# Edge indexing: node-tile boundary counts split between the Vector and Scalar engines, with the wait for the mask store moved into the next phase

A Trainium2 kernel in raw Bass, reviewed for correctness before it was run.

## The reference

~~~python
import numpy as np
import jax
import jax.numpy as jnp
def _softmax(x, axis=-1):
    return jax.nn.softmax(x, axis=axis)
def _gelu(x):
    return jax.nn.gelu(x, approximate=True)
def _silu(x):
    return jax.nn.silu(x)
def _sigmoid(x):
    return jax.nn.sigmoid(x)
def _layernorm(x, axis=-1, eps=1e-05):
    m = jnp.mean(x, axis=axis, keepdims=True)
    v = jnp.var(x, axis=axis, keepdims=True)
    return (x - m) / jnp.sqrt(v + eps)
def _scatter_add(tgt, idx, src, axis=0):
    return tgt.at[idx].add(src)
def _segment_sum(src, seg, n):
    return jax.ops.segment_sum(src, seg, n)
kernel_name = 'mk_gps_d1_gnn_r8_7c1fde'
def setup_inputs(seed: int=0):
    np.random.seed(seed)
    _w = jnp.asarray
    def _rec_inputs():
        import jax
        import jax.numpy as jnp
        _gk = jax.random.key(seed)
        x = -6.415e-05 + 1 * jax.random.normal(jax.random.fold_in(_gk, 1), (2500, 512), jnp.float32)
        src = jax.random.randint(jax.random.fold_in(_gk, 2), (40000,), 0, 2500, jnp.int32)
        dst = jnp.minimum((2500 * jax.random.uniform(jax.random.fold_in(_gk, 3), (40000,)) ** 2.0).astype(jnp.int32), 19999)
        _o = jnp.argsort(dst, stable=True)
        src = src[_o]
        dst = dst[_o]
        edge_type_10 = jax.random.randint(jax.random.fold_in(_gk, 12), (40000,), 0, 10, jnp.int32)
        edge_weight = 0.000747931 + 0.998196 * jax.random.normal(jax.random.fold_in(_gk, 13), (40000,), jnp.float32)
        return (x, src, dst, edge_type_10, edge_weight)
    x, src, dst, edge_type_10, edge_weight = _rec_inputs()
    def _L0_gnn_setup():
        import jax, jax.numpy as jnp
        import numpy as np
        N, E, H, D, C, L = (2500, 40000, 8, 64, 512, 2)
        def layer_norm(x, g, b, eps=1e-05):
            mu = x.mean(-1, keepdims=True)
            var = ((x - mu) ** 2).mean(-1, keepdims=True)
            return (x - mu) / jnp.sqrt(var + eps) * g + b
        key = jax.random.key(seed)
        ks = jax.random.split(key, 14)
        s = 0.02
        x = jax.random.normal(ks[0], (N, C), jnp.float32)
        edge_index = jax.random.randint(ks[1], (2, E), 0, N, jnp.int32)
        edge_type = jax.random.randint(ks[2], (E,), 0, 10, jnp.int32)
        edge_repre = jax.random.normal(ks[3], (E,), jnp.float32)
        Wq = jax.random.normal(ks[4], (L, C, C), jnp.float32) * s
        Wk = jax.random.normal(ks[5], (L, C, C), jnp.float32) * s
        Wv = jax.random.normal(ks[6], (L, C, C), jnp.float32) * s
        Ws = jax.random.normal(ks[7], (L, C, C), jnp.float32) * s
        bq = jnp.zeros((L, C), jnp.float32)
        bk = jnp.zeros((L, C), jnp.float32)
        bv = jnp.zeros((L, C), jnp.float32)
        bs = jnp.zeros((L, C), jnp.float32)
        W1 = jax.random.normal(ks[8], (C, 2 * C), jnp.float32) * s
        b1 = jnp.zeros((2 * C,), jnp.float32)
        W2 = jax.random.normal(ks[9], (2 * C, C), jnp.float32) * s
        b2 = jnp.zeros((C,), jnp.float32)
        ln_g = jnp.ones((C,), jnp.float32)
        ln_b = jnp.zeros((C,), jnp.float32)
        return {'x': x, 'edge_index': edge_index, 'edge_type': edge_type, 'edge_repre': edge_repre, 'Wq': Wq, 'bq': bq, 'Wk': Wk, 'bk': bk, 'Wv': Wv, 'bv': bv, 'Ws': Ws, 'bs': bs, 'W1': W1, 'b1': b1, 'W2': W2, 'b2': b2, 'ln_g': ln_g, 'ln_b': ln_b}
    _L0_gnn_all = _L0_gnn_setup()
    _L0_gnn_in = {k: v for k, v in _L0_gnn_all.items() if k in ('Wq', 'bq', 'Wk', 'bk', 'Wv', 'bv', 'Ws', 'bs', 'W1', 'b1', 'W2', 'b2', 'ln_g', 'ln_b')}
    del _L0_gnn_all
    def _L0_mix_setup():
        import jax, jax.numpy as jnp
        import numpy as np
        DIM = 512
        HEADS = 8
        DIM_HEAD = 64
        SLICE = 32
        INNER = HEADS * DIM_HEAD
        key = jax.random.key(seed)
        ks = jax.random.split(key, 8)
        B, N = (8, 1024)
        s = 0.02
        return {'x': jax.random.normal(ks[0], (B, N, DIM), dtype=jnp.float32), 'W_in': jax.random.normal(ks[1], (DIM, INNER), dtype=jnp.float32) * s, 'b_in': jnp.zeros((INNER,), dtype=jnp.float32), 'Wq': jax.random.normal(ks[2], (DIM_HEAD, SLICE), dtype=jnp.float32) * s, 'Wk': jax.random.normal(ks[3], (DIM_HEAD, SLICE), dtype=jnp.float32) * s, 'Wv': jax.random.normal(ks[4], (DIM_HEAD, DIM_HEAD), dtype=jnp.float32) * s, 'W_out': jax.random.normal(ks[5], (INNER, DIM), dtype=jnp.float32) * s, 'b_out': jnp.zeros((DIM,), dtype=jnp.float32)}
    _L0_mix_all = _L0_mix_setup()
    _L0_mix_in = {k: v for k, v in _L0_mix_all.items() if k in ('W_in', 'b_in', 'Wq', 'Wk', 'Wv', 'W_out', 'b_out')}
    del _L0_mix_all
    def _L0_ffn_setup():
        import jax, jax.numpy as jnp
        import numpy as np
        DIM = 512
        FFN_DIM = 1408
        GROUP = 128
        EPS = 1e-05
        def _quantize_weight(w, group_size):
            o, i = w.shape
            wg = w.reshape(o, i // group_size, group_size)
            scale = jnp.mean(jnp.abs(wg), axis=-1, keepdims=True) + EPS
            wq = jnp.clip(jnp.round(wg / scale), -1.0, 1.0) * scale
            return wq.reshape(o, i)
        def _bitlinear(x, w, group_size=GROUP):
            wq = w + jax.lax.stop_gradient(_quantize_weight(w, group_size) - w)
            return jnp.einsum('bsd,fd->bsf', x, wq)
        key = jax.random.key(seed)
        k_x, k_g, k_u, k_d = jax.random.split(key, 4)
        x = jax.random.normal(k_x, (8, 512, DIM), dtype=jnp.float32)
        sd_in = 1.0 / np.sqrt(DIM)
        sd_ffn = 1.0 / np.sqrt(FFN_DIM)
        w_gate = jax.random.normal(k_g, (FFN_DIM, DIM), dtype=jnp.float32) * sd_in
        w_up = jax.random.normal(k_u, (FFN_DIM, DIM), dtype=jnp.float32) * sd_in
        w_down = jax.random.normal(k_d, (DIM, FFN_DIM), dtype=jnp.float32) * sd_ffn
        return {'x': x, 'w_gate': w_gate, 'w_up': w_up, 'w_down': w_down}
    _L0_ffn_all = _L0_ffn_setup()
    _L0_ffn_in = {k: v for k, v in _L0_ffn_all.items() if k in ('w_gate', 'w_up', 'w_down')}
    del _L0_ffn_all
    return {'x': x, 'src': src, 'dst': dst, 'edge_type_10': edge_type_10, 'edge_weight': edge_weight, 'L0_gnn_Wq': _L0_gnn_in['Wq'], 'L0_gnn_bq': _L0_gnn_in['bq'], 'L0_gnn_Wk': _L0_gnn_in['Wk'], 'L0_gnn_bk': _L0_gnn_in['bk'], 'L0_gnn_Wv': _L0_gnn_in['Wv'], 'L0_gnn_bv': _L0_gnn_in['bv'], 'L0_gnn_Ws': _L0_gnn_in['Ws'], 'L0_gnn_bs': _L0_gnn_in['bs'], 'L0_gnn_W1': _L0_gnn_in['W1'], 'L0_gnn_b1': _L0_gnn_in['b1'], 'L0_gnn_W2': _L0_gnn_in['W2'], 'L0_gnn_b2': _L0_gnn_in['b2'], 'L0_gnn_ln_g': _L0_gnn_in['ln_g'], 'L0_gnn_ln_b': _L0_gnn_in['ln_b'], 'L0_mix_W_in': _L0_mix_in['W_in'], 'L0_mix_b_in': _L0_mix_in['b_in'], 'L0_mix_Wq': _L0_mix_in['Wq'], 'L0_mix_Wk': _L0_mix_in['Wk'], 'L0_mix_Wv': _L0_mix_in['Wv'], 'L0_mix_W_out': _L0_mix_in['W_out'], 'L0_mix_b_out': _L0_mix_in['b_out'], 'L0_ffn_w_gate': _L0_ffn_in['w_gate'], 'L0_ffn_w_up': _L0_ffn_in['w_up'], 'L0_ffn_w_down': _L0_ffn_in['w_down']}
def reference(x, src, dst, edge_type_10, edge_weight, L0_gnn_Wq, L0_gnn_bq, L0_gnn_Wk, L0_gnn_bk, L0_gnn_Wv, L0_gnn_bv, L0_gnn_Ws, L0_gnn_bs, L0_gnn_W1, L0_gnn_b1, L0_gnn_W2, L0_gnn_b2, L0_gnn_ln_g, L0_gnn_ln_b, L0_mix_W_in, L0_mix_b_in, L0_mix_Wq, L0_mix_Wk, L0_mix_Wv, L0_mix_W_out, L0_mix_b_out, L0_ffn_w_gate, L0_ffn_w_up, L0_ffn_w_down):
    import jax
    import jax.numpy as jnp
    def _L0_gnn_ref(x, edge_index, edge_type, edge_repre, Wq, bq, Wk, bk, Wv, bv, Ws, bs, W1, b1, W2, b2, ln_g, ln_b):
        import jax, jax.numpy as jnp
        import numpy as np
        N, E, H, D, C, L = (2500, 40000, 8, 64, 512, 2)
        def layer_norm(x, g, b, eps=1e-05):
            mu = x.mean(-1, keepdims=True)
            var = ((x - mu) ** 2).mean(-1, keepdims=True)
            return (x - mu) / jnp.sqrt(var + eps) * g + b
        src, dst = (edge_index[0], edge_index[1])
        enc = x
        scale = 1.0 / jnp.sqrt(jnp.float32(D))
        for l in range(L):
            q = (x @ Wq[l] + bq[l]).reshape(N, H, D)
            k = (x @ Wk[l] + bk[l]).reshape(N, H, D)
            v = (x @ Wv[l] + bv[l]).reshape(N, H, D)
            a = (q[dst] * k[src]).sum(-1) * scale
            amax = jax.ops.segment_max(a, dst, num_segments=N)
            amax = jnp.where(jnp.isfinite(amax), amax, 0.0)
            e = jnp.exp(a - amax[dst])
            denom = jax.ops.segment_sum(e, dst, num_segments=N)
            alpha = e / (denom[dst] + 1e-16)
            agg = jax.ops.segment_sum(alpha[:, :, None] * v[src], dst, num_segments=N).reshape(N, C)
            x = agg + (x @ Ws[l] + bs[l]) + enc
        x = layer_norm(x, ln_g, ln_b)
        x = jax.nn.relu(x @ W1 + b1) @ W2 + b2 + x
        x = layer_norm(x, ln_g, ln_b)
        return x + enc
    def _L0_mix_ref(x, W_in, b_in, Wq, Wk, Wv, W_out, b_out):
        import jax, jax.numpy as jnp
        import numpy as np
        DIM = 512
        HEADS = 8
        DIM_HEAD = 64
        SLICE = 32
        INNER = HEADS * DIM_HEAD
        B, N, C = x.shape
        x_mid = (x @ W_in + b_in).reshape(B, N, HEADS, DIM_HEAD).transpose(0, 2, 1, 3)
        q = x_mid @ Wq
        k = x_mid @ Wk
        v = x_mid @ Wv
        q = jax.nn.softmax(q, axis=-1)
        k = jax.nn.softmax(k, axis=-2)
        kv = jnp.einsum('bhns,bhnc->bhsc', k, v)
        qkv = jnp.einsum('bhns,bhsc->bhnc', q, kv)
        qkv = qkv.transpose(0, 2, 1, 3).reshape(B, N, INNER)
        return qkv @ W_out + b_out
    def _L0_ffn_ref(x, w_gate, w_up, w_down):
        import jax, jax.numpy as jnp
        import numpy as np
        DIM = 512
        FFN_DIM = 1408
        GROUP = 128
        EPS = 1e-05
        def _quantize_weight(w, group_size):
            o, i = w.shape
            wg = w.reshape(o, i // group_size, group_size)
            scale = jnp.mean(jnp.abs(wg), axis=-1, keepdims=True) + EPS
            wq = jnp.clip(jnp.round(wg / scale), -1.0, 1.0) * scale
            return wq.reshape(o, i)
        def _bitlinear(x, w, group_size=GROUP):
            wq = w + jax.lax.stop_gradient(_quantize_weight(w, group_size) - w)
            return jnp.einsum('bsd,fd->bsf', x, wq)
        gate = _bitlinear(x, w_gate)
        up = _bitlinear(x, w_up)
        h = jax.nn.silu(gate) * up
        return _bitlinear(h, w_down)
    edge_index = jnp.stack([src, dst])
    xn = _layernorm(x, axis=-1)
    x = x + _L0_gnn_ref(xn, edge_index, edge_type_10, edge_weight, L0_gnn_Wq, L0_gnn_bq, L0_gnn_Wk, L0_gnn_bk, L0_gnn_Wv, L0_gnn_bv, L0_gnn_Ws, L0_gnn_bs, L0_gnn_W1, L0_gnn_b1, L0_gnn_W2, L0_gnn_b2, L0_gnn_ln_g, L0_gnn_ln_b) + _L0_mix_ref(xn[None], L0_mix_W_in, L0_mix_b_in, L0_mix_Wq, L0_mix_Wk, L0_mix_Wv, L0_mix_W_out, L0_mix_b_out)[0]
    x = x + _L0_ffn_ref(_layernorm(x, axis=-1)[None], L0_ffn_w_gate, L0_ffn_w_up, L0_ffn_w_down)[0]
    return x
_drawn_inputs = setup_inputs
def setup_inputs(seed=0):
    import zlib
    import numpy as np
    out = dict(_drawn_inputs(seed))
    spreads = {'L0_gnn_bq': (0.0, 2.0),
     'L0_gnn_bk': (0.0, 2.0),
     'L0_gnn_bv': (0.0, 0.658),
     'L0_gnn_bs': (0.0, 0.672),
     'L0_gnn_b1': (0.0, 1.833),
     'L0_gnn_b2': (0.0, 0.796),
     'L0_gnn_ln_g': (1.0, 0.2),
     'L0_gnn_ln_b': (0.0, 0.392),
     'L0_mix_b_in': (0.0, 0.8),
     'L0_mix_b_out': (0.0, 0.76)}
    factors = {'L0_gnn_Wq': 4.442,
     'L0_gnn_Wk': 4.323,
     'L0_mix_W_in': 8.0,
     'L0_mix_Wq': 8.0,
     'L0_mix_Wk': 8.0,
     'L0_mix_Wv': 8.0,
     'L0_mix_W_out': 8.0,
     'L0_gnn_W1': 2.992,
     'L0_ffn_w_gate': 3.365,
     'L0_ffn_w_up': 3.164,
     'L0_ffn_w_down': 3.167}
    for name, (base, spread) in spreads.items():
        noise = np.random.default_rng([zlib.crc32(name.encode()), seed]).standard_normal(out[name].shape)
        drawn = base * np.exp(spread * noise) if base else spread * noise
        out[name] = jnp.asarray(drawn.astype(out[name].dtype))
    for name, factor in factors.items():
        out[name] = (out[name] * factor).astype(out[name].dtype)
    return out
~~~

## The kernel before

This version passed the check below.

Parts that the change does not touch are left out, as marked.

~~~python
from contextlib import ExitStack
import concourse.bass as bass
from concourse import mybir
P = 128
N = 2500
C = 512
KC = C // P
H = 8
D = C // H
E = 40000
LAYERS = 2
NT = -(-N // P)
NP = NT * P
LAST = N - (NT - 1) * P
ET = -(-E // P)
EK = -(-ET // P)
CH = 16
G = -(-(ET + NT - 1) // CH)
SLOTS = CH * G
RUN = G * P
USED = ET + NT - 1
U = 16
TURNS = SLOTS // U
GN = 4
GROUPS = NT // GN
NODES = GN * P
NEG = -1e30
EPS = 1e-5
F1 = 2 * C
FFN = 1408
FK = FFN // P
SL = 32
NB = 28
NV = 48
K_FIRST = NB - ET % NB
V_FIRST = NV
AW = C + H
MASKS = 3 * RUN + 2
# ... lines 39 to 42 left out
ALU = mybir.AluOpType
ACT = mybir.ActivationFunctionType
AX = mybir.AxisListType
class Memory:
# ... lines 47 to 53 left out
    def sb(self, name, shape, dt=F32):
        return self.stack.enter_context(self.nc.sbuf_tensor(f"{self.prefix}_{name}", shape, dt))
    def ps(self, name, shape, dt=F32):
        return self.stack.enter_context(self.nc.psum_tensor(f"{self.prefix}_{name}", shape, dt))
    def sem(self, name):
        self.sems.append(self.nc.alloc_semaphore(f"{self.prefix}_{name}"))
        return self.sems[-1]
class Chain:
    def __init__(self, engine, sem, base=0):
        self.engine, self.sem, self.base, self.n = engine, sem, base, 0
    def then(self, ins):
        ins.then_inc(self.sem, 1)
        self.n += 1
    def wait(self):
        self.engine.wait_ge(self.sem, self.base + self.n)
def one(ap):
    return ap.rearrange("p o c -> p (o c)")
# ... lines 71 to 85 left out
def make_constants(nc, mem, T):
# ... lines 87 to 94 left out
    with ExitStack() as stack:
# ... lines 96 to 98 left out
        with nc.Block() as block:
            @block.gpsimd
            def _(pool):
                pool.memset(ident[:], 0.0).then_inc(zeroed, 1)
                pool.iota(lane[:], [[1, P]], base=0, channel_multiplier=0,
                          allow_small_or_imprecise_dtypes=True).then_inc(built, 1)
                pool.iota(T["part"][:], [[0, 1]], base=0, channel_multiplier=1,
                          allow_small_or_imprecise_dtypes=True).then_inc(done, 1)
                pool.iota(T["minus_part"][:], [[0, 1]], base=0, channel_multiplier=-1,
                          allow_small_or_imprecise_dtypes=True).then_inc(done, 1)
                pool.wait_ge(zeroed, 1)
                pool.affine_select(out=ident[:], in_=ident[:], compare_op=ALU.not_equal, fill=1.0, base=0,
                                   pattern=[[-1, P]], channel_multiplier=1).then_inc(built, 1)
            @block.vector
            def _(vec):
# ... lines 114 to 126 left out
def share_edges(nc, mem, T):
# ... lines 128 to 132 left out
    T["local_rows"] = nc.dram_tensor("local_rows", (SLOTS, P), BF16).ap()
    T["src"] = mem.sb("src", [P, ET], I32)
    T["mask_rows"] = nc.dram_tensor("mask_rows", (P, MASKS), BF16).ap()
    T["linked"] = mem.sb("linked", [H, 2 * CH, 2 * CH], BF16)
def order_edges(nc, a, T, ordered):
    with ExitStack() as stack:
        m = Memory(nc, stack, "disorder")
        R, W = 125, E // 125
# ... lines 141 to 147 left out
        with nc.Block() as block:
# ... lines 149 to 171 left out
            def _(pe):
                pe.wait_ge(filled, 2)
                pe.wait_ge(counted, 1)
                pe.matmul(total[:], ones[:], count[:], start=True, stop=True).then_inc(summed, 1)
    with ExitStack() as stack:
        m = Memory(nc, stack, "order")
        EP = ET * P
        CHUNK = E // 10
# ... lines 180 to 189 left out
        FAR = 2 * NP
# ... lines 191 to 195 left out
        with nc.Block() as block:
            @block.gpsimd
            def _(pool):
                with pool.If(disordered(pool)):
# ... lines 200 to 203 left out
                    pool.affine_select(out=before[:], in_=before[:], compare_op=ALU.is_gt, fill=0.0, base=0,
                                       pattern=[[-1, P]], channel_multiplier=1).then_inc(filled, 1)
                    def turn(t):
                        pool.wait_ge(placed, t + 1)
# ... lines 208 to 214 left out
            def _(sp):
                with sp.If(disordered(sp)):
                    sp.wait_ge(filled, 3)
                    for k, name in enumerate(("dst", "src")):
                        sp.dma_start(tiles[:, k, 0:ET - 1], a[name][0:(ET - 1) * P].rearrange("(t p) -> p t", p=P),
                                     allow_slow_non_contiguous=True).then_inc(tiles_in, 16)
                        sp.dma_start(tiles[0:E % P, k, ET - 1:ET],
                                     a[name][(ET - 1) * P:E].rearrange("(p o) -> p o", o=1)).then_inc(tiles_in, 16)
# ... lines 223 to 228 left out
            def _(vec):
                with vec.If(disordered(vec)):
# ... lines 231 to 240 left out
                    def turn(t):
                        PER = 7
# ... lines 243 to 261 left out
def index_edges(nc, a, T, ordered, names):
    with ExitStack() as stack:
# ... lines 264 to 266 left out
        low = m.sb("low", [P, NT])
        junk = m.sb("junk", [P, EK * P])
        ones = m.sb("ones", [P, P])
        bound = m.sb("bound", [P, NT + 1])
        up = m.sb("up", [P, NT])
        ints = m.sb("ints", [P, 2, NT], I32)
        shifted = m.sb("shifted", [P, 2, NT], I32)
        flo = m.sb("flo", [P, NT])
        cnt = m.sb("cnt", [P, NT])
        some = m.sb("some", [P, NT])
        cum = m.sb("cum", [P, NT + 1])
        shift = m.sb("shift", [P, NT])
        dshift = m.sb("dshift", [P, NT])
        slot = m.sb("slot", [P, SLOTS])
        part = m.sb("part", [P, 1])
        tile_of = m.sb("tile_of", [P, SLOTS])
        etile = m.sb("etile", [P, SLOTS])
        diag = m.sb("diag", [NT, 3, NT])
        begins = m.sb("begins", [NT, 3])
        begun = m.sb("begun", [NT, SLOTS])
        opened = m.sb("opened", [NT, SLOTS])
        past = m.sb("past", [P, SLOTS])
        step_up = m.sb("step_up", [NT, P])
        step = m.sb("step", [P, SLOTS])
        pick = m.sb("pick", [P, EK, SLOTS])
        dst = m.sb("dst", [P, SLOTS])
        okl = m.sb("okl", [P, SLOTS])
        okh = m.sb("okh", [P, SLOTS])
        spread = m.sb("spread", [P, RUN])
        seg = m.sb("seg", [P, RUN])
        diff = spread
        masks = T["q_space"][:, 0:MASKS // 2].bitcast(BF16)
        w_in = m.sem("w_in")
        masked, masks_out = m.sem("masked"), m.sem("masks_out")
        ends = m.sb("ends", [P, 2, CH])
        endv = m.sb("endv", [H, 2 * CH])
        neq = T["q_space"][0:H, MASKS:MASKS + 4 * CH * CH].rearrange("p (a b) -> p a b", a=2 * CH)
        psb = m.ps("psb", [P, NT])
        psd = m.ps("psd", [P, SLOTS])
        pss = m.ps("pss", [P, SLOTS])
        pse = m.ps("pse", [H, 2 * CH])
        pst = [m.ps(f"pst{i}", [P, 4 * P]) for i in range(2)]
        psl = m.ps("psl", [P, 3, P])
        psu = m.ps("psu", [P, EK, P])
        tiled = m.sem("tiled")
        local_rows = m.sb("local_rows", [P, 3, P], BF16)
        localised, flat, kept_rows, rows_out = (m.sem(x) for x in ("localised", "flat", "kept_rows", "rows_out"))
        blocks = [(b, min(P, SLOTS - b * P)) for b in range(-(-SLOTS // P))]
        landed, filled, built, step_done, counted, summed, picked, placed, spread_done, turned, ends_done, ends_sum \
            = (m.sem(x) for x in ("landed", "filled", "built", "steps", "counted", "summed", "picked", "placed",
                                  "spread", "turned", "ends", "ends_sum"))
        copied, begun_done, stepped = m.sem("copied"), m.sem("begun"), m.sem("stepped")
        full = E // P - (EK - 1) * P
        rest = E % P
        flip_groups = [(g, min(4, G - g)) for g in range(0, G, 4)]
        with nc.Block() as block:
            @block.gpsimd
            def _(pool):
                pool.memset(raw[:, 0, :, :], -1).then_inc(filled, 1)
                pool.memset(raw[:, 1, :, :], 0).then_inc(filled, 1)
                pool.memset(ones[:], 1.0).then_inc(built, 1)
                pool.iota(slot[:], [[1, SLOTS]], base=0, channel_multiplier=0,
                          allow_small_or_imprecise_dtypes=True).then_inc(built, 1)
                pool.iota(part[:], [[0, 1]], base=0, channel_multiplier=1,
                          allow_small_or_imprecise_dtypes=True).then_inc(built, 1)
            @block.sync
            def _(sp):
                sp.wait_ge(filled, 2)
                whole = (EK - 1) * P * P
                def load(k, edges):
                    sp.dma_start(raw[:, k, 0:EK - 1, :],
                                 edges[0:whole].rearrange("(k p e) -> p k e", p=P, e=P)).then_inc(landed, 16)
                    sp.dma_start(raw[0:full, k, EK - 1, :],
                                 edges[whole:whole + full * P].rearrange("(p e) -> p e", e=P)).then_inc(landed, 16)
                    sp.dma_start(raw[full:full + 1, k, EK - 1, 0:rest],
                                 edges[E - rest:E].rearrange("(p e) -> p e", p=1)).then_inc(landed, 16)
                disorder = sp.value_load(T["disorder"][0:1, 0:1], min_val=0, max_val=E)
                with sp.If(disorder > 0):
                    for k in range(2):
                        load(k, ordered[k].rearrange("e o -> (e o)"))
                with sp.Else():
                    for k, name in enumerate(("dst", "src")):
                        load(k, a[name])
                for i in range(4 * KC):
                    j, k = divmod(i, KC)
                    sp.dma_start(T["w_rows"][:, i, :], a[f"L0_gnn_W{names[j]}"][0, k * P:(k + 1) * P, :]
                                 ).then_inc(w_in, 16)
                sp.wait_ge(kept_rows, len(blocks))
                for b, n in blocks:
                    sp.dma_start(T["local_rows"][b * P:b * P + n, :], local_rows[0:n, b, :]).then_inc(rows_out, 16)
                sp.wait_ge(masked, 1)
                sp.dma_start(T["mask_rows"], masks).then_inc(masks_out, 16)
                sp.wait_ge(rows_out, 16 * len(blocks))
                sp.wait_ge(w_in, 16 * 4 * KC)
                sp.wait_ge(masks_out, 16)
            @block.vector
            def _(vec):
                c = Chain(vec, step_done)
                vec.wait_ge(landed, 96)
                c.then(vec.tensor_scalar(rows[:, 0], raw[:, 0], 1.0, None, ALU.add))
                c.then(vec.tensor_copy(rows[:, 1], raw[:, 1]))
                c.wait()
                for d in range(NT):
                    c.then(vec.tensor_scalar(junk[:], rows[:, 0].rearrange("p k e -> p (k e)"),
                                             float(P * (d + 1)), 0.0, ALU.is_le, ALU.add,
                                             accum_out=low[:, d:d + 1]))
                    c.wait()
                vec.nop().then_inc(counted, 1)
                vec.wait_ge(tiled, 1)
                c.then(vec.tensor_copy(T["src"][:], psu[:].rearrange("p k e -> p (k e)")[:, 0:ET]))
                vec.wait_ge(summed, 1)
                c.then(vec.memset(bound[:, 0:1], 0.0))
                c.then(vec.tensor_scalar(bound[:, 1:NT + 1], psb[:], -float(EK * P * P - E), None, ALU.add))
                c.wait()
                c.then(vec.tensor_scalar(up[:], bound[:, 1:NT + 1], float(P - 1), None, ALU.add))
                c.then(vec.tensor_copy(ints[:, 0, :], bound[:, 0:NT]))
                c.then(vec.tensor_tensor(some[:], bound[:, 1:NT + 1], bound[:, 0:NT], ALU.is_gt))
                c.wait()
                c.then(vec.tensor_copy(ints[:, 1, :], up[:]))
                c.wait()
                c.then(vec.tensor_scalar(shifted[:], ints[:], 7, None, ALU.logical_shift_right))
                c.wait()
                c.then(vec.tensor_copy(flo[:], shifted[:, 0, :]))
                c.then(vec.tensor_tensor(cnt[:], shifted[:, 1, :], shifted[:, 0, :], ALU.subtract))
                c.wait()
                c.then(vec.tensor_tensor(cnt[:], cnt[:], some[:], ALU.mult))
                c.then(vec.memset(cum[:, 0:1], 0.0))
                c.wait()
                c.then(vec.tensor_tensor_scan(cum[:, 1:NT + 1], ones[:, 0:NT], cnt[:], 0.0, ALU.mult, ALU.add))
                c.wait()
                c.then(vec.tensor_tensor(shift[:], flo[:], cum[:, 0:NT], ALU.subtract))
                vec.wait_ge(built, 3)
                c.then(vec.memset(dshift[:, 0:1], 0.0))
                c.wait()
                c.then(vec.tensor_tensor(dshift[:, 1:NT], shift[:, 1:NT], shift[:, 0:NT - 1], ALU.subtract))
# ... lines 402 to 412 left out
                c.wait()
                vec.nop().then_inc(begun_done, 1)
                vec.wait_ge(stepped, 3)
                c.then(vec.tensor_scalar(tile_of[:], psd[:], -1.0, None, ALU.add))
# ... lines 417 to 430 left out
                c.wait()
                vec.nop().then_inc(picked, 1)
                vec.wait_ge(placed, 1)
                c.then(vec.memset(T["local"][:, SLOTS:], -1.0))
# ... lines 435 to 438 left out
                c.wait()
                vec.nop().then_inc(localised, 1)
                c.then(vec.tensor_scalar(okl[:], T["local"][:, 0:SLOTS], 0.0, None, ALU.is_ge))
                c.then(vec.tensor_scalar(okh[:], T["local"][:, 0:SLOTS], float(P), None, ALU.is_lt))
# ... lines 443 to 452 left out
                c.wait()
                vec.nop().then_inc(spread_done, 1)
                vec.wait_ge(flat, 1)
                for b, n in blocks:
# ... lines 457 to 469 left out
                c.wait()
                vec.nop().then_inc(ends_done, 1)
                c.then(vec.tensor_scalar(same[:, 1:RUN], diff[:, 1:RUN], NEG, None, ALU.mult))
                c.wait()
                vec.nop().then_inc(masked, 1)
                vec.wait_ge(ends_sum, 1)
                c.then(vec.tensor_copy(endv[:], pse[:]))
# ... lines 477 to 483 left out
            def _(pe):
# ... lines 485 to 489 left out
                pe.wait_ge(counted, 1)
                pe.matmul(psb[:], ones[:], low[:], start=True, stop=True).then_inc(summed, 1)
                pe.wait_ge(begun_done, 1)
                pe.matmul(psd[:], ones[0:NT, :], begun[:], start=True, stop=True).then_inc(stepped, 1)
                pe.matmul(pss[:], step_up[:], begun[:], start=True, stop=True).then_inc(stepped, 1)
                pe.matmul(pst[0][:, 0:SLOTS], step_up[:], opened[:], start=True, stop=True).then_inc(stepped, 1)
                pe.wait_ge(picked, 1)
                for b in range(EK):
# ... lines 498 to 512 left out
                pe.matmul(pse[:], T["head_of"][:], ends[:].rearrange("p e c -> p (e c)"), start=True,
                          stop=True).then_inc(ends_sum, 1)
def normalise_project(nc, a, T, xn_dram, k_dram, later_v, base_dram, ternary, names):
    with ExitStack() as stack:
        layer, XB = 0, 3
        m = Memory(nc, stack, f"proj{layer}")
        RAW = 4
        S_, K_, Q_, V_ = range(4)
# ... lines 521 to 544 left out
        UNITS = 3 * FK
# ... lines 546 to 565 left out
        with nc.Block() as block:
            @block.sync
            def _(sp):
# ... lines 569 to 579 left out
                for j, n in enumerate(names):
                    sp.dma_start(bias[:, j], a[f"L0_gnn_b{n}"][layer, :].partition_broadcast(P)).then_inc(bias_in, 16)
                store(0)
                store(1)
# ... lines 584 to 672 left out
            def _(act):
# ... lines 674 to 678 left out
                def size(u):
# ... lines 680 to 684 left out
                    for c in range(KC):
                        act.activation(mag[:, u % RAW, c, :].bitcast(F32), quant[:, u % RAW, c, :], ACT.Abs,
                                       accum_out=sums[:, u, c:c + 1]).then_inc(sized, 1)
                def sign(u):
                    act.wait_ge(sized, (u + 1) * KC)
                    ins = act.activation(quant[:, u % RAW], quant[:, u % RAW], ACT.Sign)
                    if u % 3 < 2:
                        ins.then_inc(signed, 1)
                        return
                    ins.then_inc(plain, 1)
                    act.wait_ge(plain, u // 3 + 1)
                    act.wait_ge(halved, u + 1)
                    for c in range(KC):
                        ins = act.activation(quant[:, u % RAW, c, :], quant[:, u % RAW, c, :], ACT.Copy,
                                             scale=down_scale[:, u // 3, c:c + 1])
                    ins.then_inc(signed, 1)
                def take(u):
                    act.wait_ge(unit_turned, u + 1)
                    act.copy(mag[:, u % RAW], psW[u % 2][:]).then_inc(taken, 1)
                ln.root(act, 0)
                ln.root(act, 1)
                for i in range(4 * KC):
                    act.copy(w[:, 0, i, :], T["w_rows"][:, i, :]).then_inc(w_highs, 1)
                    if i == KC - 1:
                        high(0)
                act.wait_ge(bias_in, 16 * 4)
                act.copy(bias_parts[0:1, 0, :], bias[0:1, V_, :]).then_inc(bias_high, 1)
                def q_part(i):
                    act.wait_ge(ready, i * 3 + Q_ + 1)
                    act.copy(qp[:, 0, i, :], qsum[:]).then_inc(rounded, 1)
                for i in range(NT):
                    if i + 1 < NT:
                        high(i + 1)
                    if i:
                        q_part(i - 1)
                    if i + 2 < NT:
                        ln.root(act, i + 2)
                    for u in units(i):
                        size(u)
                    for u in units(i - 1):
                        take(u)
                    act.wait_ge(ready, i * 3 + K_ + 1)
                    act.dma_start(k_dram[i * P:(i + 1) * P, :], out[:, i % 2, :]).then_inc(k_out[i % 2], 16)
                    for u in units(i):
                        sign(u)
                q_part(NT - 1)
                for b in range(2):
                    act.wait_ge(k_out[b], 16 * (NT // 2))
            @block.vector
            def _(vec):
                def normalise(i):
                    vec.wait_ge(x_in[i % XB], i // XB * 16 + 16)
                    if i:
                        vec.wait_ge(normed, i)
                    ln.stats(vec, lambda n: x[:, i % XB, :], i)
                    ln.scale(vec, i)
                    ln.apply(vec, 0, x[:, i % XB, :], x[:, i % XB, :]).then_inc(normed, 1)
                def low(i):
                    vec.wait_ge(xT_high, i + 1)
                    vec.tensor_tensor(xT[:, i % 2, 1].rearrange("p k n -> p (k n)"), psT[i % 2][:],
# ... lines 745 to 785 left out
                def add(i, j):
# ... lines 787 to 796 left out
                    into = qsum[:] if j == Q_ else out[:, b, :]
                    vec.tensor_tensor(into, psP[(3 * i + j) % 4][:], bias[:, j, :], ALU.add).then_inc(ready, 1)
                for i in range(NT):
                    if i + 1 < NT:
# ... lines 801 to 816 left out
            def _(pool):
                ln.set_eps(pool)
                pool.wait_ge(bias_in, 16 * 4)
                for i in range(NT):
                    pool.wait_ge(normed, i + 1)
                    if i >= 2:
                        pool.wait_ge(base_out[i % 2], i // 2 * 16)
                    pool.tensor_tensor(enc[:, i % 2, :], x[:, i % XB, :], bias[:, S_, :], ALU.add).then_inc(biased, 1)
                    if i == NT - 1 - XB:
                        pool.wait_ge(turned, i + 1)
# ... lines 827 to 829 left out
def combine_project(nc, a, T, agg_dram, enc_dram, k_dram, later_v, base_dram):
    with ExitStack() as stack:
# ... lines 832 to 834 left out
        S_, K_, Q_, V_ = range(4)
# ... lines 836 to 860 left out
        with nc.Block() as block:
            @block.sync
            def _(sp):
# ... lines 864 to 870 left out
                for j, n in enumerate(names):
                    for k in range(KC):
                        i = j * KC + k
                        sp.dma_start(T["w_rows"][:, i, :], a[f"L0_gnn_W{n}"][layer, k * P:(k + 1) * P, :]
                                     ).then_inc(w_in[i], 16)
                    sp.dma_start(bias[:, j], a[f"L0_gnn_b{n}"][layer, :].partition_broadcast(P)).then_inc(bias_in, 16)
                load_enc(0)
                load_enc(1)
# ... lines 879 to 924 left out
            def _(act):
# ... lines 926 to 935 left out
                act.wait_ge(bias_in, 16 * 4)
                act.copy(bias_parts[0:1, 0, :], bias[0:1, V_, :]).then_inc(bias_high, 1)
                for i in range(NT):
                    if i + 1 < NT:
# ... lines 940 to 947 left out
            def _(vec):
                def combine_tile(i):
# ... lines 950 to 960 left out
                    vec.tensor_tensor(x[:, i % XB, :], x[:, i % XB, :], agg[:, i % XB, 0:C], ALU.add
                                      ).then_inc(combined, 1)
                def low(i):
                    vec.wait_ge(xT_high, i + 1)
                    vec.tensor_tensor(xT[:, i % 2, 1].rearrange("p k n -> p (k n)"), psT[i % 2][:],
# ... lines 966 to 982 left out
                for i in range(NT):
# ... lines 984 to 990 left out
                    for j in range(3):
# ... lines 992 to 1000 left out
                        into = qsum[:] if j == Q_ else out[:, b, :]
                        vec.tensor_tensor(into, psP[(3 * i + j) % 4][:], bias[:, j, :], ALU.add).then_inc(ready, 1)
                q_less(NT - 1)
            @block.gpsimd
            def _(pool):
                pool.wait_ge(bias_in, 16 * 4)
                for i in range(NT):
                    pool.wait_ge(enc_in[i % 2], i // 2 * 16 + 16)
                    pool.tensor_tensor(enc[:, i % 2, :], enc[:, i % 2, :], bias[:, S_, :], ALU.add).then_inc(biased, 1)
def node_tiles(nc, engine, T, slot, n):
    return nc.values_load_multi_w_load_instructions(T["tile_of"][0:1, bass.ds(slot, n)], engines=[engine.engine],
# ... lines 1012 to 1018 left out
def edge_attention(nc, a, T, layer, k_dram, v_dram, later_v, agg_dram, q_space, y_space, scores):
    with ExitStack() as stack:
        m = Memory(nc, stack, f"edge{layer}")
        B, V, R, QB = 4, 3, 16, 5
        AB = 4
        BATCHES = USED // B
        PER_ROWS = 8
        AHEAD = 6
        ring = m.sb("ring", [P, NV, C])
        XH = 3
# ... lines 1029 to 1041 left out
        V_AT = [4 + i * 10 // 3 for i in range(NT)]
# ... lines 1043 to 1094 left out
        with nc.Block() as block:
            @block.sync
            def _(sp):
# ... lines 1098 to 1123 left out
                BLOCKS = -(-USED // PER_ROWS)
# ... lines 1125 to 1161 left out
            def _(pool):
                FLIGHT = 4
                def gather(n, rows, t):
                    if n >= FLIGHT:
                        pool.wait_ge(*landing[n - FLIGHT])
# ... lines 1167 to 1189 left out
            def _(vec):
# ... lines 1191 to 1233 left out
                c.wait()
                vec.nop().then_inc(ends_done, 1)
                vec.tensor_copy(lane, T["lane"][:]).then_inc(laned, 1)
                vec.wait_ge(ends_in, 1)
# ... lines 1238 to 1289 left out
            def _(act):
# ... lines 1291 to 1302 left out
                def store_v(i):
                    act.wait_ge(v_kept, i + 1)
                    act.dma_start(v_dram[i * P:(i + 1) * P, :], v_new).then_inc(v_stored, 16)
                act.activation(ones_r[:], T["ident"][0:2, :], ACT.Relu, bias=1.0, scale=0.0).then_inc(ones_high, 1)
                for j in range(BATCHES):
                    if j >= 2:
                        reduce(j - 2)
                    act.wait_ge(spread, j + 1)
                    act.activation(apart[:, j % 2, :], psB, ACT.Abs,
                                   bias=T["minus_part"][:, 0:1]).then_inc(distant, 1)
                    if j >= 2:
                        act.wait_ge(queried, j * B - B)
# ... lines 1315 to 1330 left out
                for n in range(len(parts) + 1):
                    if n < len(parts):
                        g, k = parts[n]
                        act.wait_ge(ready, n + 1)
                        act.activation(rows[:, g * P:(g + k) * P], rows[:, g * P:(g + k) * P], ACT.Exp,
                                       scale=float(D) ** -0.5).then_inc(exped, 1)
                    if n:
                        g, k = parts[n - 1]
# ... lines 1339 to 1343 left out
                for d in range(NT):
# ... lines 1345 to 1348 left out
                    for e, (lo, hi) in enumerate(halves):
                        act.copy(agg[:, d % AB, lo:hi], psA[:, d % 2, e, 0:hi - lo]).then_inc(kept, 1)
                    act.wait_ge(kept, 2 * d + 2)
                    act.copy(psA[:, d % 2, :, 0:C // 2 + H], zeros).then_inc(evicted, 1)
                    act.dma_start(agg_dram[d * P:(d + 1) * P, :], agg[:, d % AB, :]).then_inc(agg_out[d % AB], 16)
# ... lines 1354 to 1356 left out
            def _(pe):
# ... lines 1358 to 1367 left out
                base = nc.snap(bases, min_val=NB, max_val=NB + 1)
                def spare_row(n, rows=slice(0, P)):
                    return one(ring[rows, bass.ds(base + n, 1), :].bitcast(F32R))
                def project_v(i, k):
# ... lines 1372 to 1416 left out
                pe.matmul(pse, T["head_of"][:], ends[:].rearrange("p e c -> p (e c)"), start=True,
                          stop=True).then_inc(ends_in, 1)
                pe.wait_ge(best_done, 1)
                pe.matmul(psb, T["of_head"][:], best[:], start=True, stop=True).then_inc(best_out, 1)
                for n, (g, k) in enumerate(parts):
                    pe.wait_ge(exped, n + 1)
# ... lines 1423 to 1443 left out
class LayerNorm:
# ... lines 1445 to 1463 left out
    def root(self, act, turn=0):
        if isinstance(turn, int) and turn == 0:
            act.wait_ge(self.have_eps, 1)
        act.wait_ge(self.have_mv, (turn + 1) * self.n)
        act.activation(self.std[:], self.mv[:, :, 1], ACT.Sqrt, bias=self.eps[:, 0:1]).then_inc(self.have_std, 1)
    def scale(self, vec, turn=0):
        vec.wait_ge(self.have_std, turn + 1)
        vec.reciprocal(self.rstd[:], self.std[:]).then_inc(self.have_rstd, 1)
# ... lines 1472 to 1482 left out
def node_mlp(nc, a, T, y_dram, enc_dram, qT, folded, x3_dram, y3_dram):
    with ExitStack() as stack:
        m = Memory(nc, stack, "mlp")
        FC = F1 // P
        RAW = 4
# ... lines 1488 to 1524 left out
        with nc.Block() as block:
            @block.sync
            def _(sp):
# ... lines 1528 to 1530 left out
                for i, (rows, _part) in enumerate(pieces):
# ... lines 1532 to 1534 left out
                    if i >= RAW:
                        sp.wait_ge(w_lows, i + 1 - RAW)
                    sp.dma_start(raw[:, i % RAW, :], rows).then_inc(w_in[i % RAW], 16)
                sp.dma_start(yres[:], rows_of(y_dram, 0)).then_inc(yres_in, 16)
                sp.dma_start(enc[:], rows_of(enc_dram, 0)).then_inc(enc_in, 16)
# ... lines 1540 to 1625 left out
            def _(act):
# ... lines 1627 to 1642 left out
                def group(g, end):
                    for f in range(FC):
                        act.wait_ge(hidden, g * FC + f + 1)
                        if later(g) or f >= 2:
                            act.wait_ge(hT_in, g * FC + f - 1)
                        act.activation(h[:, f % 2, :], psH[f % 2][:], ACT.Relu, bias=b1[:, f:f + 1]).then_inc(h_in, 1)
                        act.wait_ge(h_in, g * FC + f + 1)
                        act.copy(hT[:, 0, f, :], h[:, f % 2, :]).then_inc(hT_high, 1)
# ... lines 1651 to 1689 left out
            def _(vec):
                def low(g, n):
                    vec.wait_ge(yT_high, g * GN + n + 1)
                    vec.tensor_tensor(yT[:, 1, :, n * P:(n + 1) * P], psT[n % 2][:],
# ... lines 1694 to 1741 left out
def combine_and_project_slices(nc, a, T, xn_dram, agg_dram, base_dram, y_dram, qT, folded):
    with ExitStack() as stack:
        m = Memory(nc, stack, "slice")
        HS = H * SL
        VW = 4 * D + 1
# ... lines 1747 to 1787 left out
        with nc.Block() as block:
# ... lines 1789 to 1976 left out
            def _(vec):
                vec.wait_ge(s["ones_in"], 4)
                def k_top(g, n, rows):
                    km = kmax[0:rows, :].rearrange("p (c w) -> p c w", c=KC)
                    vec.wait_ge(s["kv_in"], g * GN + n + 1)
                    if later(g) or n:
                        vec.wait_ge(s["kmaxed"], g * GN + n)
                    vec.tensor_tensor(km, km, psQ[n % 2][0:rows, :, W2:2 * W2], ALU.max).then_inc(s["kmaxed"], 1)
                def low(g):
                    for n in range(GN):
                        vec.wait_ge(s["xT_high"], g * GN + n + 1)
# ... lines 1988 to 2077 left out
def gated_ffn(nc, a, T, ternary, x3_dram, y3_dram, out):
    with ExitStack() as stack:
        m = Memory(nc, stack, "ffn")
        W = {"gateT": m.sb("gateT", [P, KC, FFN], F32R), "upT": m.sb("upT", [P, KC, FFN], F32R),
# ... lines 2082 to 2098 left out
        ON_POOL = [f for f in range(FK) if f % 2 == 1]
        ON_VEC = [f for f in range(FK) if f % 2 == 0]
# ... lines 2101 to 2104 left out
        with nc.Block() as block:
# ... lines 2106 to 2181 left out
            def _(act):
# ... lines 2183 to 2185 left out
                for n in range(GN):
                    high(0, n)
                def scale(g, f, j):
                    if later(g) or f >= 2:
                        act.wait_ge(multiplied, before(g, f))
                    for k in range(2):
                        act.wait_ge(partial, ((g * FK + f) * 2 + j) * KC + k + 1)
                        act.activation(sums[:, f % 2, j, k, :], psP[k][:], ACT.Copy,
                                       scale=W["means"][:, j, f * KC + k:f * KC + k + 1]).then_inc(scaled, 1)
                def smooth(g, f):
                    act.wait_ge(summed, (g * FK + f) * 2 + 1)
# ... lines 2197 to 2231 left out
            def _(vec):
                def low(g, n):
                    vec.wait_ge(yT_high, g * GN + n + 1)
                    vec.tensor_tensor(yT[:, 1, :, n * P:(n + 1) * P], psT[n % 2][:],
# ... lines 2236 to 2259 left out
                def group(g, end):
# ... lines 2261 to 2267 left out
                        if f - 1 in ON_VEC:
                            vec.wait_ge(hT_high, g * FK + f)
                            vec.tensor_tensor(hT[:, 1, f - 1, :], h[:, (f - 1) % 2, :], hT[:, 0, f - 1, :].bitcast(F32),
                                              ALU.subtract).then_inc(low_vec, 1)
                    if not end:
                        low(g + 1, 0)
                        low(g + 1, 1)
                    vec.wait_ge(res_in, g * 16 + 16)
                    for n in range(GN):
                        vec.wait_ge(out_done, g * GN + n + 1)
                        vec.tensor_tensor(res[:, n, :], psO[n % 2][:], res[:, n, :], ALU.add).then_inc(done, 1)
                        if not end and n + 2 < GN:
                            low(g + 1, n + 2)
                turns_ahead(vec, GROUPS, group)
def gps_layer(nc, a, out):
    with ExitStack() as whole:
        kept = Memory(nc, whole, "kept")
        T = {}
        xn, k, v, base, y1, x3, y3 = (nc.dram_tensor(n, (NP, C), F32).ap() for n in (
            "xn_rows", "k_rows", "v_rows", "base_rows", "y1_rows", "x3_rows", "y3_rows"))
        agg_rows = nc.dram_tensor("agg_rows", (NP, AW), F32).ap()
        later_v = {n: nc.dram_tensor(f"v_{n}", shape, F32).ap() for n, shape in (
            ("xT", (NP, 2 * C)), ("w", (P, 2 * KC * C)), ("bias", (1, 2 * C)))}
        ternary = {"means": kept.sb("means", [P, 2, FK * KC]),
                   "rows": [nc.dram_tensor(n, (FFN, C if n != "down_rows" else 2 * C), F32).ap()
                            for n in ("gate_rows", "up_rows", "down_rows")]}
        make_constants(nc, kept, T)
        with ExitStack() as edges:
            share_edges(nc, Memory(nc, edges, "edges"), T)
            ordered = [nc.dram_tensor(n, (ET * P, 1), I32).ap() for n in ("ordered_dst", "ordered_src")]
            order_edges(nc, a, T, ordered)
            for layer in range(LAYERS):
                with ExitStack() as stack:
                    m = Memory(nc, stack, f"layer{layer}")
                    q_space = m.sb("q_space", [P, 2 * NT * C], F32R)
                    T["q_space"] = q_space[:].bitcast(F32)
                    T["w_rows"] = T["q_space"][:, NT * C:NT * C + 4 * KC * C].rearrange("p (i c) -> p i c", c=C)
                    T["q_parts"] = q_space[:].rearrange("p (k t c) -> p k t c", k=2, t=NT)
                    if layer:
                        combine_project(nc, a, T, agg_rows, xn, k, later_v, base)
                    else:
                        index_edges(nc, a, T, ordered, ("s", "k", "q", "v"))
                        normalise_project(nc, a, T, xn, k, later_v, base, ternary, ("s", "k", "q", "v"))
                    y_space = m.sb("y_space", [P, C])
                    scores = m.sb("scores", [P, SLOTS * H])
                    edge_attention(nc, a, T, layer, k, v, later_v, agg_rows, q_space[:].bitcast(F32), y_space, scores)
        with ExitStack() as stack:
            m = Memory(nc, stack, "mix")
            qT = m.sb("qT", [P, 2, NP])
            folded = m.sb("folded", [P, 2, C])
            combine_and_project_slices(nc, a, T, xn, agg_rows, base, y1, qT, folded)
            node_mlp(nc, a, T, y1, xn, qT, folded, x3, y3)
        gated_ffn(nc, a, T, ternary, x3, y3, out)
def kernel(**inputs):
    import numpy as np
# ... lines 2323 to 2326 left out
    for name in inputs:
# ... lines 2328 to 2330 left out
        aps[name] = nc.dram_tensor(name, arrays[name].shape, mybir.dt.from_np(arrays[name].dtype),
                                   kind="ExternalInput").ap()
    out = nc.dram_tensor("out", (N, C), F32, kind="ExternalOutput").ap()
# ... lines 2334 to 2336 left out
~~~

## The change

The twenty counts of destinations at or below each node-tile boundary kept the Vector engine busy alone, so the upper ten move to the idle Scalar engine. It sums `Sign(bound + 0.5 - row)` along each partition, and the Vector engine turns that sum back into a count with `(balance + EK*P) * 0.5`. The wait for the mask store also leaves the end of the indexing block. A semaphore that outlives the block is awaited just before the first overwrite of the masks in `q_space`, so the store overlaps the start of the projection.

~~~diff
--- before.py
+++ after.py
@@ -296,9 +296,14 @@
         seg = m.sb("seg", [P, RUN])
         diff = spread
         masks = T["q_space"][:, 0:MASKS // 2].bitcast(BF16)
         w_in = m.sem("w_in")
-        masked, masks_out = m.sem("masked"), m.sem("masks_out")
+        masked, masks_out = m.sem("masked"), T["masks_out"]
+        HALF = NT // 2
+        bounds = m.sb("bounds", [P, HALF])
+        signs = m.sb("signs", [P, EK * P])
+        balance = m.sb("balance", [P, HALF])
+        ranged, balanced = m.sem("ranged"), m.sem("balanced")
         ends = m.sb("ends", [P, 2, CH])
         endv = m.sb("endv", [H, 2 * CH])
         neq = T["q_space"][0:H, MASKS:MASKS + 4 * CH * CH].rearrange("p (a b) -> p a b", a=2 * CH)
         psb = m.ps("psb", [P, NT])
@@ -326,8 +331,12 @@
                 pool.memset(raw[:, 1, :, :], 0).then_inc(filled, 1)
                 pool.memset(ones[:], 1.0).then_inc(built, 1)
                 pool.iota(slot[:], [[1, SLOTS]], base=0, channel_multiplier=0,
                           allow_small_or_imprecise_dtypes=True).then_inc(built, 1)
+                pool.iota(bounds[:], [[P, HALF]], base=HALF * P + P, channel_multiplier=0,
+                          allow_small_or_imprecise_dtypes=True).then_inc(ranged, 1)
+                pool.wait_ge(ranged, 1)
+                pool.tensor_scalar(bounds[:], bounds[:], 0.5, None, ALU.add).then_inc(ranged, 1)
                 pool.iota(part[:], [[0, 1]], base=0, channel_multiplier=1,
                           allow_small_or_imprecise_dtypes=True).then_inc(built, 1)
             @block.sync
             def _(sp):
@@ -357,21 +366,30 @@
                 sp.wait_ge(masked, 1)
                 sp.dma_start(T["mask_rows"], masks).then_inc(masks_out, 16)
                 sp.wait_ge(rows_out, 16 * len(blocks))
                 sp.wait_ge(w_in, 16 * 4 * KC)
-                sp.wait_ge(masks_out, 16)
+            @block.scalar
+            def _(act):
+                act.wait_ge(ranged, 3)
+                for d in range(HALF):
+                    act.activation(signs[:], rows[:, 0].rearrange("p k e -> p (k e)"), ACT.Sign, bias=bounds[:, d:d + 1],
+                                   scale=-1.0, accum_out=balance[:, d:d + 1]).then_inc(balanced, 1)
             @block.vector
             def _(vec):
                 c = Chain(vec, step_done)
                 vec.wait_ge(landed, 96)
                 c.then(vec.tensor_scalar(rows[:, 0], raw[:, 0], 1.0, None, ALU.add))
                 c.then(vec.tensor_copy(rows[:, 1], raw[:, 1]))
                 c.wait()
-                for d in range(NT):
+                vec.nop().then_inc(ranged, 1)
+                for d in range(HALF):
                     c.then(vec.tensor_scalar(junk[:], rows[:, 0].rearrange("p k e -> p (k e)"),
                                              float(P * (d + 1)), 0.0, ALU.is_le, ALU.add,
                                              accum_out=low[:, d:d + 1]))
                     c.wait()
+                vec.wait_ge(balanced, HALF)
+                c.then(vec.tensor_scalar(low[:, HALF:], balance[:], float(EK * P), 0.5, ALU.add, ALU.mult))
+                c.wait()
                 vec.nop().then_inc(counted, 1)
                 vec.wait_ge(tiled, 1)
                 c.then(vec.tensor_copy(T["src"][:], psu[:].rearrange("p k e -> p (k e)")[:, 0:ET]))
                 vec.wait_ge(summed, 1)
@@ -709,8 +727,10 @@
                         high(0)
                 act.wait_ge(bias_in, 16 * 4)
                 act.copy(bias_parts[0:1, 0, :], bias[0:1, V_, :]).then_inc(bias_high, 1)
                 def q_part(i):
+                    if i == 0:
+                        act.wait_ge(T["masks_out"], 16)
                     act.wait_ge(ready, i * 3 + Q_ + 1)
                     act.copy(qp[:, 0, i, :], qsum[:]).then_inc(rounded, 1)
                 for i in range(NT):
                     if i + 1 < NT:
@@ -2291,8 +2311,9 @@
         ternary = {"means": kept.sb("means", [P, 2, FK * KC]),
                    "rows": [nc.dram_tensor(n, (FFN, C if n != "down_rows" else 2 * C), F32).ap()
                             for n in ("gate_rows", "up_rows", "down_rows")]}
         make_constants(nc, kept, T)
+        T["masks_out"] = kept.sem("masks_out")
         with ExitStack() as edges:
             share_edges(nc, Memory(nc, edges, "edges"), T)
             ordered = [nc.dram_tensor(n, (ET * P, 1), I32).ap() for n in ("ordered_dst", "ordered_src")]
             order_edges(nc, a, T, ordered)
~~~

## The check

The check is the build for the chip, then a run in the instruction-level simulator with its race detector on. The run must end, and the outputs must be finite and agree with the reference within bounds. The ways it can end:

A. it passes
B. a data race: two accesses to the same memory (SBUF, PSUM or DRAM) that nothing orders, a PSUM bank conflict among them
C. a semaphore race: a wait that different increments can meet, or an increment or clear that is not ordered with a wait and can change what the wait sees
D. deadlock or hang: instructions wait on each other for ever, whether the build finds the cycle, the simulator stops, or the run times out
E. NaN or inf turns up in an output or on the way
F. wrong values: finite, but they differ from the reference by more than the check allows
G. a read of memory that was never written or still holds another tile's data, or an access out of bounds
H. the build refuses the kernel: no space, an operand or instruction that the hardware rules do not allow, or a check of the builder such as low-precision accumulation
I. the chip stops the program with an error

## The review, before the run

**Sizes.** NT = 20, HALF = 10, ET = 313, EK = 3, so each partition holds 384 edge entries. G = 21, RUN = 2688, MASKS = 8066, and the masks fill `q_space` columns 0 to 4032.

**Numerics, safe.** `bounds[d]` is 1408 + 128d + 0.5, which is the old threshold `P * (d + 1)` for d = 10..19 plus a half. Rows hold integers up to 2500, so Sign never sees zero. The sum is 2·count − 384, and `(balance + 384) * 0.5` gives the count exactly in fp32. Padding rows are 0 and count as below every bound, as before. `low[:, HALF:]` has ten columns, as does `balance`.

**Space, safe.** `signs` takes 1536 bytes per partition and the other two tensors 40 bytes each. PSUM is untouched.

**Mask store, safe on the visible lines.** The DMA reads `q_space` columns 0..4032. The visible writer there is `act.copy(qp[:, 0, i, :], qsum[:])`. The same engine now waits `act.wait_ge(T["masks_out"], 16)` at i == 0, before any such copy. The semaphore belongs to `kept`, so leaving `index_edges` neither frees nor clears it under the store. The reader of `mask_rows` comes in a later block, after the Scalar engine's wait.

**`balanced`, safe.** There are ten increments, all from the Scalar engine, and one wait for ten before `balance` is read. `counted` still follows `c.wait()`.

**Deadlock, none seen.** The Scalar engine needs `ranged` at 3: two increments from GpSimd and one from Vector. None of the three depends on the Scalar engine.

**`ranged`, least trusted.** It has three increments from two engines:
- the `iota` on `bounds`;
- the in-place `pool.tensor_scalar(bounds[:], bounds[:], 0.5, ...)`;
- `vec.nop().then_inc(ranged, 1)`.

The Scalar engine's `wait_ge(ranged, 3)` needs all three, so it is sound. The GpSimd `pool.wait_ge(ranged, 1)` is meant to wait for the iota alone, but any one increment meets it.

Nothing orders the Vector nop after that wait. The nop's history is the two `raw` memsets, then `filled`, the sync loads, `landed` at 96 and the two conversions. The `bounds` iota comes after those memsets in GpSimd's program, and no link in the chain depends on it. Vector waits for `built` only much later.

By the semaphores alone, the nop can therefore raise `ranged` to 1 while the iota is unfinished. The `tensor_scalar` would then read `bounds` too early. With likely timings the iota finishes long before the loads land, so the values would be right, but a race detector judges order rather than luck. One semaphore for GpSimd's own step and another for Vector's row signal would close it.

**`signs` on the Scalar engine, second suspicion.** Ten activations write the same `signs[:]` with no wait between them. Neighbouring code waits in such cases. The Vector loop has `c.wait()` after each write of `junk`. The Scalar engine's `sign(u)` waits on its own `sized` before overwriting `quant`, and `normalise` waits on its own `normed`. If the detector treats unsynchronised writes of one engine as unordered, this is a data race. It would come after the nop, since the Scalar engine starts only once `ranged` is 3.

**Cross-engine reads.** The Scalar and Vector engines both only read `rows[:, 0]` during the counts. The rows are complete before the nop, because `c.wait()` precedes it.

Chances: A 22%, B 24%, C 46%, D 2%, E 1%, F 2%, G 1%, H 2%, I 0%.

Forecast: C

## The result

The version failed with a semaphore race.

~~~text
SemaphoreRace: DVE (I-443) increments semaphore 103:index_ranged from 2 to 3 and is not ordered after Pool (I-370)'s wait for it >= 1, which can be met by Pool (I-368) (incremented it to 1) and also by this update: on hardware the wait may pass after either.
~~~

## The repair

A later version passed the same check. Against the failing version:

~~~diff
--- before.py
+++ after.py
@@ -363,30 +363,32 @@
                 sp.wait_ge(kept_rows, len(blocks))
                 for b, n in blocks:
                     sp.dma_start(T["local_rows"][b * P:b * P + n, :], local_rows[0:n, b, :]).then_inc(rows_out, 16)
                 sp.wait_ge(masked, 1)
                 sp.dma_start(T["mask_rows"], masks).then_inc(masks_out, 16)
                 sp.wait_ge(rows_out, 16 * len(blocks))
                 sp.wait_ge(w_in, 16 * 4 * KC)
             @block.scalar
             def _(act):
-                act.wait_ge(ranged, 3)
+                act.wait_ge(ranged, 2)
+                act.wait_ge(step_done, 2)
                 for d in range(HALF):
+                    if d:
+                        act.wait_ge(balanced, d)
                     act.activation(signs[:], rows[:, 0].rearrange("p k e -> p (k e)"), ACT.Sign, bias=bounds[:, d:d + 1],
                                    scale=-1.0, accum_out=balance[:, d:d + 1]).then_inc(balanced, 1)
             @block.vector
             def _(vec):
                 c = Chain(vec, step_done)
                 vec.wait_ge(landed, 96)
                 c.then(vec.tensor_scalar(rows[:, 0], raw[:, 0], 1.0, None, ALU.add))
                 c.then(vec.tensor_copy(rows[:, 1], raw[:, 1]))
                 c.wait()
-                vec.nop().then_inc(ranged, 1)
                 for d in range(HALF):
                     c.then(vec.tensor_scalar(junk[:], rows[:, 0].rearrange("p k e -> p (k e)"),
                                              float(P * (d + 1)), 0.0, ALU.is_le, ALU.add,
                                              accum_out=low[:, d:d + 1]))
                     c.wait()
                 vec.wait_ge(balanced, HALF)
                 c.then(vec.tensor_scalar(low[:, HALF:], balance[:], float(EK * P), 0.5, ALU.add, ALU.mult))
                 c.wait()
                 vec.nop().then_inc(counted, 1)
~~~

## Which parts matter

Each of these was run through the same check:

- only the part of the repair at lines 372 to 374 (from `act.wait_ge(ranged, 3)`) of the failing version: failed with a semaphore race, as before
- only the part of the repair at lines 383 to 383 (from `vec.nop().then_inc(ranged, 1)`) of the failing version: deadlocked ("DeadlockException: Deadlock detected! / simulate(): machine quiescent with 54 timeline(s) still parked — deadlock: /   core 0 I-417: parked on SemWait { wait: SyncWait { sync_type: semaphore, id: 108, ant_name: Some("index_kept_rows"), wait_mode: sem_ge_imm, wait_value: Some(3), wait_reg: None }, receive_overhead_ns: 0 }")

## Why

**The fault.** One semaphore, `ranged`, carries two different facts. GpSimd uses it for its own step on `bounds`, and Vector uses it to say that the rows are ready. Its three increments are these:

- the `iota` on `bounds`, with `.then_inc(ranged, 1)`;
- `pool.tensor_scalar(bounds[:], bounds[:], 0.5, None, ALU.add).then_inc(ranged, 1)`, which follows `pool.wait_ge(ranged, 1)`;
- `vec.nop().then_inc(ranged, 1)`.

The wait for 1 is meant to hold until the iota is done, but a threshold cannot tell whose increment it counts.

**The order of events.** The message can be matched to the source. The only DVE increment of `ranged` is the nop, so that is I-443. The only Pool increment that can raise it to 1 before GpSimd's own wait is the iota, so that is I-368.

In the simulated run the iota took `ranged` to 1, the `tensor_scalar` to 2 and the nop to 3. That order was a matter of timing. The nop's history is the two `raw` memsets, `filled` at 2, six loads (`landed` at 96), then the two conversions and `c.wait()`. The iota comes after those memsets in GpSimd's program, and nothing in the nop's history depends on it. The nop could therefore raise `ranged` from 0 to 1 and meet GpSimd's wait. This is the tool's "can be met by Pool (I-368) (incremented it to 1) and also by this update".

`act.wait_ge(ranged, 3)` is not the wait in the message. It needs all three increments, whatever their order.

**What the repair does.** Removing `vec.nop().then_inc(ranged, 1)` removes the competing increment. Only GpSimd then raises `ranged`, and its second increment stands behind the wait for 1, so the iota alone can meet that wait.

The Scalar engine's wait must change with it. `act.wait_ge(ranged, 2)` covers the finished `bounds`. `act.wait_ge(step_done, 2)` covers the rows: the first two `c.then` calls are the two conversions, and the third increment follows `c.wait()`, so no later step can stand in for either of them. This is a cure: GpSimd's step stays on `ranged`, the rows are read from Vector's own chain semaphore, and nothing is merely hidden from the check.

**What the runs of parts decide.** Changing only the Scalar side left the nop in place, and the race came back as before.

Removing only the nop deadlocked. In code order:

- Sync reaches `sp.wait_ge(kept_rows, len(blocks))`. SLOTS is 336, so there are 3 blocks, as in the tool's `wait_value: Some(3)`.
- Scalar reaches `act.wait_ge(ranged, 3)`, which now gets only two increments.
- Vector reaches `vec.wait_ge(balanced, HALF)`, before its nop on `counted`.

So Scalar waits for an increment that no longer exists. Vector waits for Scalar's ten increments of `balanced`, and TensorE's `pe.wait_ge(counted, 1)` waits for Vector. The parked wait on `kept_rows` in the message is most likely downstream of this; the lines that raise it are left out.

**What is not settled.** `if d: act.wait_ge(balanced, d)` orders successive writes of `signs` and has no part in this message. The runs without that line are the failing version, which ended with the semaphore race, and the part that only removes the nop, which deadlocked before the Scalar engine's loop, so whether its absence would have been reported next is not shown. The repair without that line: not run. No run shows wrong values.

## On a chip

An early pass of the wait is possible in principle but improbable: Vector's nop comes only after six DMAs, which the Trainium skill's page "DMA: Bandwidth & Descriptors" gives about 2 µs of fixed cost each, and two conversions, while the iota waits for none of these. If the nop did come first, `tensor_scalar` could start without the intended wait; the skill's "GPSIMD Engine Reference" reports stale reads between GpSimd instructions for partitions that a different core wrote, whereas here each core reads the partitions it wrote itself. No chip run is shown, so harm there is not established.

## The review in hindsight

The review was right. The deciding step was to list the increments of `ranged` by engine and ask of each wait which increments could meet it: "The GpSimd `pool.wait_ge(ranged, 1)` is meant to wait for the iota alone, but any one increment meets it." It then traced the nop's history back through `landed` and `filled` to the `raw` memsets, and showed that the iota lies after them with no link.

It also separated the harmless wait for 3 from the faulty wait for 1. It proposed one semaphore for GpSimd's step and another for Vector's signal, which is the shape of the repair.

Its second suspicion, the unordered writes of `signs`, was placed after the nop in time. The repair does add a wait there, but no run shows whether the check would have objected. One sentence was firmer than the evidence: "The `tensor_scalar` would then read `bounds` too early." Passing the wait early removes the guarantee. It does not by itself show a stale read, since both instructions run on the same engine over the same partitions.

## What to carry to other kernels

When a second engine is given an increment on a semaphore that already has a wait at a lower count, list every increment and ask whether the new one could arrive first and meet the lower wait. A final wait for the full total can be sound while an intermediate one on the same semaphore is not. Where the new increment could meet the lower wait, give each engine's fact its own semaphore, and when an increment is removed, change every wait that counted it in the same edit: here the removal alone deadlocked and the changed wait alone still raced.
